# A change to a kernel

A Trainium2 kernel in raw Bass. Each change is traced through the code before it is run; then its result is given, and at the end why.

## The inputs

From the reference program:

~~~python
kernel_name = 'mk_prb_d1_jaxref_r8_34d001'
_drawn_inputs = setup_inputs
def setup_inputs(seed: int=0):
    np.random.seed(seed)
    _w = jnp.asarray
    def _L0_attn_setup():
        import jax, jax.numpy as jnp
        import numpy as np
        B, T, D = (1, 256, 512)
        H, G = (32, 8)
        HD = D // H
        REP = H // G
        KV_DIM = 2 * HD * G
        key = jax.random.key(seed)
        k0, k1, k2, k3 = jax.random.split(key, 4)
        x = jax.random.normal(k0, (B, T, D), dtype=jnp.float32)
        Wq = jax.random.normal(k1, (D, D), dtype=jnp.float32) * 0.02
        Wkv = jax.random.normal(k2, (D, KV_DIM), dtype=jnp.float32) * 0.02
        Wo = jax.random.normal(k3, (D, D), dtype=jnp.float32) * 0.02
        bo = jnp.zeros((D,), dtype=jnp.float32)
        return {'x': x, 'Wq': Wq, 'Wkv': Wkv, 'Wo': Wo, 'bo': bo}
    _L0_attn_in = _L0_attn_setup()
    def _L0_ffn_setup():
        import jax, jax.numpy as jnp
        import numpy as np
        H = 512
        I = 256
        E = 16
        TOPK = 4
        SI = 256
        key = jax.random.key(seed)
        ks = jax.random.split(key, 9)
        s = 0.02
        return {'hidden_states': jax.random.normal(ks[0], (2, 256, H), dtype=jnp.float32), 'gate_w': jax.random.normal(ks[1], (E, H), dtype=jnp.float32) * s, 'bias': jnp.zeros((E,), dtype=jnp.float32), 'Wg': jax.random.normal(ks[2], (E, I, H), dtype=jnp.float32) * s, 'Wu': jax.random.normal(ks[3], (E, I, H), dtype=jnp.float32) * s, 'Wd': jax.random.normal(ks[4], (E, H, I), dtype=jnp.float32) * s, 'Sg': jax.random.normal(ks[5], (SI, H), dtype=jnp.float32) * s, 'Su': jax.random.normal(ks[6], (SI, H), dtype=jnp.float32) * s, 'Sd': jax.random.normal(ks[7], (H, SI), dtype=jnp.float32) * s}
    _L0_ffn_in = _L0_ffn_setup()
    _d = {'L0_attn_x': _L0_attn_in['x'], 'L0_attn_Wq': _L0_attn_in['Wq'], 'L0_attn_Wkv': _L0_attn_in['Wkv'], 'L0_attn_Wo': _L0_attn_in['Wo'], 'L0_attn_bo': _L0_attn_in['bo'], 'L0_ffn_gate_w': _L0_ffn_in['gate_w'], 'L0_ffn_bias': _L0_ffn_in['bias'], 'L0_ffn_Wg': _L0_ffn_in['Wg'], 'L0_ffn_Wu': _L0_ffn_in['Wu'], 'L0_ffn_Wd': _L0_ffn_in['Wd'], 'L0_ffn_Sg': _L0_ffn_in['Sg'], 'L0_ffn_Su': _L0_ffn_in['Su'], 'L0_ffn_Sd': _L0_ffn_in['Sd']}
    _x0 = _d['L0_attn_x']
    _d['L0_attn_x'] = jax.random.normal(jax.random.fold_in(jax.random.key(seed), 1), (4, 256, 512), dtype=_x0.dtype)
    del _x0
    return _d
def setup_inputs(seed=0):
    import zlib
    import numpy as np
    out = dict(_drawn_inputs(seed))
    spreads = {'L0_attn_bo': (0.0, 0.1), 'L0_ffn_bias': (0.0, 0.53)}
    factors = {'L0_attn_Wq': 8.0,
     'L0_ffn_gate_w': 4.329,
     'L0_ffn_Wg': 3.313,
     'L0_ffn_Wu': 3.262,
     'L0_ffn_Wd': 3.241}
    for name, (base, spread) in spreads.items():
        noise = np.random.default_rng([zlib.crc32(name.encode()), seed]).standard_normal(out[name].shape)
        drawn = base * np.exp(spread * noise) if base else spread * noise
        out[name] = jnp.asarray(drawn.astype(out[name].dtype))
    for name, factor in factors.items():
        out[name] = (out[name] * factor).astype(out[name].dtype)
    return out
~~~

## The kernel

This version passes the check below. Parts that the changes do not touch are left out, as marked.

~~~python
from contextlib import ExitStack
import concourse.bass as bass
from concourse import mybir
F32 = mybir.dt.float32
F32R = mybir.dt.float32r
BF16 = mybir.dt.bfloat16
F16 = mybir.dt.float16
I32 = mybir.dt.int32
ALU = mybir.AluOpType
ACT = mybir.ActivationFunctionType
AX = mybir.AxisListType
P = 128
B, T, D = 4, 256, 512
NTOK = B * T
NT = NTOK // P
KD = D // P
H, G = 32, 8
HD = D // H
REP = H // G
QT = T // P
NE, TOPK, FI = 16, 4, 256
FK = FI // P
NSLOT = (TOPK * NTOK + (NE - TOPK) + NE * (P - 1)) // P
BESIDE = ((0, 1), (2,), (3,), (4, 5), (6,), (7, 8), (9,), (10, 11))
SPS = sum(len(s) for s in BESIDE)
assert B * SPS == NSLOT + 1 and SPS % 2 == 0
NCOL = 1 + NSLOT
WCOLS = KD * 2 * FI + FK * D
GUC = KD * 2 * FI
PARTS = (slice(0, GUC), slice(GUC, WCOLS))
HALVES = (slice(0, GUC // 2), slice(GUC // 2, GUC))
STEPS = HALVES + PARTS[1:]
VG = G * HD + NE
TERMS = ((0, 0), (1, 0), (2, 0), (0, 1), (1, 1), (0, 2))
QROWS = len(TERMS) * HD
MROWS = 2
VCOL = 3 * HD + 1
QF = H * HD // P
SCALE = HD ** -0.5
BIG = 1.0e30
EPS = 1e-5
class Steps:
    def __init__(self, eng, sem):
        self.eng, self.sem, self.n = eng, sem, 0
    def did(self, instruction):
        instruction.then_inc(self.sem, 1)
        self.n += 1
    def wait(self):
        self.eng.wait_ge(self.sem, self.n)
def block_program(nc, x, wqk, wvg, wo, bo, ebias, wexp, out):
    xn_rows = nc.dram_tensor("xn_rows", [NTOK + P, D], F32, kind="Internal").ap()
    q_parts = nc.dram_tensor("q_parts", [B, HD, 3, H, T], BF16, kind="Internal").ap()
    k_parts = nc.dram_tensor("k_parts", [3, G, HD, NTOK], BF16, kind="Internal").ap()
    ctx = ExitStack()
    with ctx:
        def sb(name, shape, dt):
            return ctx.enter_context(nc.sbuf_tensor(name, shape, dt))
        def sem(name):
            return ctx.enter_context(nc.semaphore(name))
        xn = sb("xn", [P, NT, D], F32)
        xT = sb("xT", [P, KD, NTOK], F32)
        wraw = sb("wraw", [P, 2, WCOLS], F32)
        wsplit = sb("wsplit", [P, 2, 2, WCOLS], F32R)
        wqk_sb = sb("wqk_sb", [P, KD, (H + G) * HD], F32)
        wo_sb = sb("wo_sb", [P, KD, D], F32)
        bo_sb = sb("bo_sb", [P, D], F32)
        ebias_sb = sb("ebias_sb", [P, NE], F32)
        stage = sb("stage", [P, 2 * QF * T], F32)
        parts = stage[:, 0:3 * QF * T // 2].bitcast(BF16).rearrange("p (c f t) -> p c f t", c=3, f=QF)
        rest = stage[:, 3 * QF * T // 2:3 * QF * T // 2 + T]
        q_pack = sb("q_pack", [P, H, T], BF16)
        k_pack = sb("k_pack", [P, G, T], BF16)
# ... lines 73 to 93 left out
        att = xflat[:, 3072:4096].rearrange("p (a d) -> p a d", a=QT)
# ... lines 95 to 106 left out
        ctxT = stage[:, 0:QT * D].rearrange("p (a k n) -> p a k n", a=QT, k=KD)
# ... lines 108 to 133 left out
        def as_bf16(a, cols):
            return a.bitcast(BF16)[:, 0:cols]
# ... lines 136 to 142 left out
        psum = ctx.enter_context(nc.psum_tensor("psum", [P, 8, 512], F32))
        def bank(i, cols=512):
            return psum[:, i, 0:cols]
        def sems(names):
            return [sem(n) for n in names.split()]
# ... lines 148 to 161 left out
        wvg_in, wqk_in, wo_in, small_in = sems("wvg_in wqk_in wo_in small_in")
# ... lines 163 to 167 left out
        y_out = [sem(f"y_out{i}") for i in range(2)]
        parts_out = [sem(f"parts_out{i}") for i in range(QF)]
        packed = [sem(f"packed{i}") for i in range(2)]
        def arrivals(e):
            return e // 2 + 1 + e % 2
        HALF_PACK = 6 * 16
        U1 = NT + 1
        GU, XT, DN, PV = 5, 6, 7, 4
        WO = (PV, 3)
        block = ctx.enter_context(nc.Block())
        def pack_half(eng, half, b):
            heads = slice(H // 2 * half, H // 2 * (half + 1))
            groups = slice(G // 2 * half, G // 2 * (half + 1))
            for part, (first, terms) in enumerate(((0, 3), (3, 2), (5, 1))):
                rows = slice(HD * first, HD * (first + terms))
                eng.dma_start(q_pack[rows, heads, :].rearrange("r h t -> r (h t)"),
                              q_parts[b, :, 0:terms, heads, :].rearrange("r c h t -> r c (h t)")).then_inc(packed[half], 16)
                eng.dma_start(k_pack[rows, groups, :].rearrange("r c t -> r (c t)"),
                              k_parts[part, 2 * b + half, :, :].rearrange("r (a n) -> r a n", a=1)
                              .broadcast_to([HD, terms, NTOK])).then_inc(packed[half], 16)
        def q_rows(b, f):
            return q_parts[b, :, :, P // HD * f:P // HD * (f + 1), :].rearrange("r c h t -> h r c t")
        @block.sync
        def _(sp):
# ... lines 192 to 195 left out
            sp.dma_start(ebias_sb[:, :], ebias.rearrange("(a n) -> a n", a=1).broadcast_to([P, NE])).then_inc(small_in, 16)
            sp.dma_start(bo_sb[:, :], bo.rearrange("(a n) -> a n", a=1).broadcast_to([P, D])).then_inc(small_in, 16)
            sp.dma_start(wqk_sb[:, :, :], wqk).then_inc(wqk_in, 16)
            def load_base(t):
                sp.dma_start(base[:, t % 2, :], x[t * P:(t + 1) * P, :]).then_inc(base_in[t % 2], 16)
# ... lines 201 to 232 left out
            def announce(part, e):
                sp.wait_ge(we_in[part][e % 2], 16 * arrivals(e))
                sp.sem_inc(w_ready[part], 1)
            def load(part, e):
                sp.wait_ge(w_low[part], (2 - part) * (e - 1))
                sp.dma_start(wraw[:, e % 2, PARTS[part]], wexp[e, :, PARTS[part]]).then_inc(we_in[part][e % 2], 16)
            sp.dma_start(wo_sb[:, :, :], wo).then_inc(wo_in, 16)
            announce(0, 1)
            for e in range(2, NE):
# ... lines 242 to 251 left out
        def _(pool):
# ... lines 253 to 286 left out
            half_rows = NTOK + P // 2
            pool.dma_start(out[NTOK:half_rows, :], bo_sb[0:P // 2, :]).then_inc(y_out[0], 16)
            pool.dma_start(out[half_rows:NTOK + P, :], bo_sb[P // 2:P, :]).then_inc(y_out[1], 16)
            pool.dma_start(xn_rows[NTOK:NTOK + P, :], bo_sb[:, :]).then_inc(att_out, 16)
            for k in range(TOPK):
                pool.wait_ge(cols_set, k + 1)
                for c in range(2):
                    nc.gpsimd.tensor_tensor(col_token[:, k, :, c], at_col[:, k],
                                            token_b[:, c, :].rearrange("p (t a) -> p t a", a=1).broadcast_to([P, NT, NCOL]),
                                            ALU.mult).then_inc(tokens_set, 1)
            for f in range(QF):
                pool.wait_ge(parts_out[f], 16)
            for k in range(TOPK):
                for c in range(3):
                    nc.gpsimd.tensor_tensor(col_gate3[:, k] if c == 2 else col_gate[:, k, :, c], at_col[:, k],
                                            gate3[:, c, :, k:k + 1].broadcast_to([P, NT, NCOL]), ALU.mult).then_inc(gates_set, 1)
            pool.wait_ge(att_out, 16)
            pool.wait_ge(gates_set, 3 * TOPK)
            pool.wait_ge(tab_ready, 1)
            pool.wait_ge(xn_stored, 16 * NT)
            def rows_of(s):
                return bass.IndirectOffsetOnAxis(ap=tab[:, s + 1, 0:1].bitcast(I32), axis=0)
            def gather(s, par, free):
                if free is not None:
                    pool.wait_ge(xt_ps, free)
                nc.gpsimd.indirect_dma_start(out=xg[:, par, :], out_offset=None, in_=xn_rows,
                                             in_offset=rows_of(s)).then_inc(xg_in[par], 16)
            def causal(b, g):
                pool.wait_ge(exp_done, G * b + g + 2)
                first = pexp[:, g % 2, 0:1024].rearrange("p (r q) -> p r q", r=REP)[:, :, 0:P]
                second = pexp[:, g % 2, 1024:1536].rearrange("p (r q) -> p r q", r=REP)
                for block_ in (first, second):
                    nc.gpsimd.affine_select(out=block_, in_=block_, compare_op=ALU.is_ge, fill=0.0, base=0,
                                            pattern=[[0, REP], [1, P]], channel_multiplier=-1).then_inc(masked, 1)
            def add_rows(b, j):
                s, par = SPS * b + (j - 1), 1 - j % 2
                pool.wait_ge(y_sb, s + 3)
                pool.wait_ge(y_out[1 - par], 8 * SPS * b + 16 * ((j + 1) // 2 + 1))
                if j == 0:
                    pool.wait_ge(att_out, 16 * b + 16)
                nc.gpsimd.indirect_dma_start(out=out, out_offset=rows_of(s), in_=ysb[:, par, :], in_offset=None,
                                             compute_op=ALU.add).then_inc(y_out[par], 16)
            def down_low(place, number):
                pool.wait_ge(w_high[1], number)
                nc.gpsimd.tensor_tensor(wsplit[:, place, 1, PARTS[1]], wraw[:, place, PARTS[1]],
                                        wsplit[:, place, 0, PARTS[1]].bitcast(F32), ALU.subtract).then_inc(w_low[1], 1)
            def down_low_of(s):
                number = pool.value_load(where[0:1, 2, s + 1:s + 2], min_val=0, max_val=NE)
                with pool.If(number > 0):
                    place = pool.value_load(where[0:1, 0, s + 1:s + 2], min_val=0, max_val=1)
                    down_low(bass.ds(place, 1), number)
                pool.end_ifs()
            def add_attention(b):
                pool.wait_ge(att_sb, QT * b + (QT + 1))
                pool.wait_ge(y_out[0], 8 * SPS * b + (8 * SPS + 16))
                pool.dma_start(out[T * b:T * (b + 1), :].rearrange("(t p) d -> p t d", p=P), att[:, :, :],
                               accum_op=ALU.add).then_inc(att_out, 16)
            def sequence(b, last):
                for g in range(G):
                    causal(b, g)
                    for j in BESIDE[g]:
                        if not (last and j + 3 >= SPS - 1):
                            gather(SPS * b + (j + 3), 1 - j % 2, SPS * b + (j + 2))
                        if not (last and j == SPS - 1):
                            down_low_of(SPS * b + j)
                        add_rows(b, j)
                add_attention(b)
            gather(0, 0, None)
            gather(1, 1, None)
            gather(2, 0, 1)
            down_low(0, 1)
            pool.wait_ge(att_out, 16)
            for each in stored:
                pool.wait_ge(each, 8 * NT)
            for b in range(B):
                sequence(b, b == B - 1)
            pool.wait_ge(att_out, 16 * B + 16)
        @block.scalar
        def _(act):
            S = nc.scalar.activation
            act.sem_inc(y_sb, 1)
            act.sem_inc(w_high[0], 1)
            act.wait_ge(sqrt_in, 1)
            S(sm[:, 1, :], sm[:, 0, :], ACT.Sqrt).then_inc(sqrt_done, 1)
            for t in range(NT):
                act.wait_ge(xnT_ps, t + 1)
                S(xT[:, :, t * P:(t + 1) * P], bank(t % 2).rearrange("p (k n) -> p k n", k=KD),
                  ACT.Copy).then_inc(xnT_sb, 1)
            for t in range(NT):
# ... lines 376 to 380 left out
            def high_part(n, f, src):
                act.wait_ge(proj_ps, n + 1)
                S(parts[:, 0, f, :], src, ACT.Copy).then_inc(hi_done, 1)
            for n in range(B + QF):
                if n == B:
                    act.wait_ge(we_in[0][1], 16)
# ... lines 387 to 389 left out
                    act.wait_ge(k_out, 16 * B)
                high_part(n, n % QF, bank(n % 4, T))
            def tanh(n, par):
                act.wait_ge(gu_ps, n + 1 - (n >= U1) if isinstance(n, int) else n)
                if not isinstance(n, int) or n >= 2:
                    act.wait_ge(z_done, n - 1)
                S(th[:, par, :], bank(GU, FI), ACT.Tanh, scale=0.5).then_inc(th_done, 1)
            def z_high(n, par, source=DN):
                act.wait_ge(zt_ps, n + 1)
                S(zT[:, par, 0, :, :], bank(source, FI).rearrange("p (k n) -> p k n", k=FK),
                  ACT.Copy).then_inc(zt_high, 1)
            def x_high(s, par):
                act.wait_ge(xt_ps, s + 1)
                S(xgT[:, par, 0, :, :], bank(XT).rearrange("p (k n) -> p k n", k=KD), ACT.Copy).then_inc(xt_high, 1)
            def weights_high(place, number, cols, part):
                act.wait_ge(w_ready[part], number)
                S(wsplit[:, place, 0, cols], wraw[:, place, cols], ACT.Copy).then_inc(w_high[part], 1)
            def slot_parts(s, par, more):
                if not more:
                    z_high(s + (U1 - 1), par)
                    return
                number = act.value_load(where[0:1, 2, s + 2:s + 3], min_val=0, max_val=NE)
                with act.If(number > 0):
                    place = act.value_load(where[0:1, 0, s + 2:s + 3], min_val=0, max_val=1)
                    x_high(s + 1, par)
                    z_high(s + (U1 - 1), par)
                    weights_high(bass.ds(place, 1), number, HALVES[0], 0)
                    weights_high(bass.ds(place, 1), number, HALVES[1], 0)
                with act.Else():
                    x_high(s + 1, par)
                    z_high(s + (U1 - 1), par)
                act.end_ifs()
            def down_high(s):
                number = act.value_load(where[0:1, 2, s + 1:s + 2], min_val=0, max_val=NE)
                with act.If(number > 0):
                    place = act.value_load(where[0:1, 0, s + 1:s + 2], min_val=0, max_val=1)
                    weights_high(bass.ds(place, 1), number, PARTS[1], 1)
                act.end_ifs()
            def y_evac(b, j):
                s, par = SPS * b + (j - 1), 1 - j % 2
                act.wait_ge(dn_ps, s + (U1 + 1))
                act.wait_ge(y_out[par], 8 * SPS * b + 16 * (j // 2 + 1))
                S(ysb[:, par, :], bank(DN), ACT.Copy, scale=tab[:, s + 1, 1:2]).then_inc(y_sb, 1)
            def xs_high_part(n):
                S(xgT[:, n % 2, 0, :, :], xT[:, :, n * P:(n + 1) * P], ACT.Copy).then_inc(xs_high, 1)
# ... lines 435 to 442 left out
            z_high(NT - 1, 1, XT)
            def minus_maxima(idx, half):
                act.wait_ge(nmT_ps, idx + 1)
                S(negmT[:, :], psum[0:MROWS * QT * H // 2, 3, 0:P], ACT.Copy).then_inc(nmT_sb, 1)
                act.wait_ge(nmT_sb, idx + 1)
                act.dma_start(q_pack[QROWS:QROWS + MROWS, H // 2 * half:H // 2 * (half + 1), :]
                              .rearrange("p h (q c) -> p (h q) c", q=QT),
                              negmT[:, :]).then_inc(nm_in, 16)
            minus_maxima(0, 0)
            for i, cols in enumerate(STEPS):
                if i == 2:
# ... lines 454 to 459 left out
            for each in stored:
                act.wait_ge(each, 8 * NT)
            def numerators(b, g):
                act.wait_ge(st_ps, G * b + g + 1)
                act.wait_ge(lo16_done, G * b + g + 1)
                S(pexp[:, g % 2, :], psum[:, 0:3, :].rearrange("p a n -> p (a n)"), ACT.Exp,
                  scale=SCALE).then_inc(exp_done, 1)
            def high16(b, g):
                act.wait_ge(masked, 2 * (G * b + g + 1))
                act.wait_ge(pv_ps, G * b + g + 1)
                S(phi[:, g % 2, :], pexp[:, g % 2, :], ACT.Copy).then_inc(hi16_done, 1)
            def context_evac(b):
                for qt in range(QT):
                    act.wait_ge(ct_ps, QT * b + qt + 1)
                    S(ctxT[:, qt, :, :], bank(qt).rearrange("p (k n) -> p k n", k=KD), ACT.Copy).then_inc(ct_sb, 1)
            def sequence(b, last):
                for g in range(G):
                    numerators(b, g)
                    if g % 4 == 3 and not last:
                        for f in (g // 2 - 1, g // 2):
                            act.wait_ge(parts_out[f], 16 * (b + 2))
                        pack_half(act, g // 4, b + 1)
                    if g < QF and not last:
                        high_part(QF * b + (B + QF + g), g, bank(3, T))
                    for j in BESIDE[g]:
                        s = SPS * b + j
                        slot_parts(s, 1 - j % 2, not (last and j + 1 >= SPS - 1))
                        if j == BESIDE[g][-1] and (g == 3 or g == 7 and not last):
                            minus_maxima(2 * b + (g // 4 + 1), 1 - g // 4)
                        if not (last and j == SPS - 1):
                            tanh(s + U1, j % 2)
                        if j == BESIDE[g][0]:
                            high16(b, g)
                        if j == BESIDE[g][0] and g < QF and not last:
                            act.wait_ge(lo_done, QF * b + (B + QF + g + 1))
                            act.dma_start(q_rows(b + 1, g), parts[:, :, g, :]).then_inc(parts_out[g], 16)
                        if not (last and j == SPS - 1):
                            down_high(s)
                        y_evac(b, j)
                if not last:
                    for f in range(QF):
                        act.wait_ge(parts_out[f], 16 * (b + 2))
                context_evac(b)
            for b in range(B):
                sequence(b, b == B - 1)
        @block.vector
        def _(dve):
            own = Steps(dve, dve_step)
            V = nc.vector
            def op(ins):
                own.did(ins)
                own.wait()
            dve.sem_inc(lo16_done, 2)
            dve.sem_inc(csum_done, 1)
            dve.sem_inc(att_sb, 1)
            own.did(V.memset(k_pack[QROWS:P, :, :], 1.0))
            own.did(V.memset(v_pack[:, :, :, 3 * HD:VCOL + 1], 1.0))
# ... lines 517 to 533 left out
            def over_experts(a):
                return a.rearrange("p (t a) -> p t a", a=1).broadcast_to([P, NT, NE])
# ... lines 536 to 546 left out
            def low_part(n, f, src):
                dve.wait_ge(hi_done, n + 1)
                if n:
                    dve.wait_ge(lo_done, n)
                op(V.tensor_tensor(rest, src, parts[:, 0, f, :], ALU.subtract))
                op(V.tensor_copy(parts[:, 1, f, :], rest))
                V.tensor_tensor(parts[:, 2, f, :], rest, parts[:, 1, f, :], ALU.subtract).then_inc(lo_done, 1)
# ... lines 554 to 579 left out
            def per_choice(a):
                return a.rearrange("p t (a e) -> p t a e", a=1).broadcast_to([P, NT, TOPK, NE])
# ... lines 582 to 668 left out
            def gated(n, par):
                dve.wait_ge(th_done, n + 1 - (n >= U1) if isinstance(n, int) else n)
                if not isinstance(n, int) or n:
                    dve.wait_ge(z_done, n)
                own.did(V.scalar_tensor_tensor(out=zh[:, :], in0=th[:, par, :], scalar=1.0, in1=bank(GU, FI),
                                               op0=ALU.add, op1=ALU.mult))
                own.wait()
                if not isinstance(n, int) or n >= 2:
                    dve.wait_ge(zt_ps, n - 1)
                V.scalar_tensor_tensor(out=zz[:, par, :], in0=zh[:, :], scalar=0.5, in1=psum[:, GU, FI:2 * FI],
                                       op0=ALU.mult, op1=ALU.mult).then_inc(z_done, 1)
# ... lines 680 to 689 left out
            def maxima(m, g):
                for qt in range(QT):
                    dve.wait_ge(max_ps, QT * m + qt + 1)
                    s_ = (psum[:, 1:3, :] if qt else psum[:, 0:1, :]).rearrange("p a (r n) -> p (a r) n", n=(qt + 1) * P)
                    V.tensor_reduce(negm[:, g // 4, 0, REP * (g % 4):REP * (g % 4) + REP, qt], s_, AX.X, ALU.max,
                                    negate=True).then_inc(negm_done, 1)
                if g % 4 == 3:
                    dve.wait_ge(negm_done, QT * (m + 1))
                    whole, remainder = (negm[:, g // 4, c].rearrange("p h q -> p (h q)") for c in range(MROWS))
                    op(V.tensor_copy(negm_b[:, :], whole))
                    V.tensor_tensor(remainder, whole, negm_b[:, :], ALU.subtract).then_inc(negm_split, 1)
# ... lines 701 to 729 left out
            def x_low(s, par):
                dve.wait_ge(xt_high, s + 1)
                V.tensor_tensor(xgT[:, par, 1, :, :], bank(XT).rearrange("p (k n) -> p k n", k=KD),
                                xgT[:, par, 0, :, :].bitcast(F32), ALU.subtract).then_inc(xt_sb, 1)
            def gu_low(place, number, half):
                dve.wait_ge(w_high[0], 2 * number + half)
                V.tensor_tensor(wsplit[:, place, 1, HALVES[half]], wraw[:, place, HALVES[half]],
                                wsplit[:, place, 0, HALVES[half]].bitcast(F32), ALU.subtract).then_inc(w_low[0], 1)
            def slot_parts(s, par, more):
                if not more:
                    z_low(s + (U1 - 1), par)
                    return
                number = dve.value_load(where[0:1, 2, s + 2:s + 3], min_val=0, max_val=NE)
                with dve.If(number > 0):
                    place = dve.value_load(where[0:1, 0, s + 2:s + 3], min_val=0, max_val=1)
                    x_low(s + 1, par)
                    z_low(s + (U1 - 1), par)
                    gu_low(bass.ds(place, 1), number, 0)
                    gu_low(bass.ds(place, 1), number, 1)
                with dve.Else():
                    x_low(s + 1, par)
                    z_low(s + (U1 - 1), par)
                dve.end_ifs()
            def low16(b, g):
                dve.wait_ge(hi16_done, G * b + g + 1)
                V.tensor_tensor(plo[:, g % 2, :], pexp[:, g % 2, :], phi[:, g % 2, :], ALU.subtract).then_inc(lo16_done, 1)
            def context(b, g):
                i = G * b + g
                dve.wait_ge(pv_ps, i + 3)
                sums = bank(PV, QT * REP * VCOL).rearrange("p (c n) -> p c n", c=QT * REP)
                own.did(V.reciprocal(den[:, :], sums[:, :, VCOL - 1]))
                V.tensor_reduce(csum[:, :, :], sums[:, :, 0:3 * HD].rearrange("p c (j d) -> p c d j", j=3), AX.X,
                                ALU.add).then_inc(csum_done, 1)
                own.wait()
                dve.wait_ge(csum_done, i + 2)
                V.tensor_tensor(ctxs[:, :, g * REP * HD:(g + 1) * REP * HD].rearrange("p a (r d) -> p a r d", r=REP),
                                csum[:, :, :].rearrange("p (a r) d -> p a r d", a=QT),
                                den[:, :].rearrange("p (a r c) -> p a r c", a=QT, c=1).broadcast_to([P, QT, REP, HD]),
                                ALU.mult).then_inc(ctx_done, 1)
                dve.wait_ge(ctx_done, i + 1)
            def attention_out(b):
                for qt in range(QT):
                    dve.wait_ge(wo_ps, QT * b + qt + 1)
                    if qt == 0:
                        dve.wait_ge(att_out, 16 * b + 16)
                    V.tensor_tensor(att[:, qt, :], bank(WO[qt]), bo_sb[:, :], ALU.add).then_inc(att_sb, 1)
            def sequence(b, last):
                for g in range(G):
                    if g < QF and not last:
                        low_part(QF * b + (B + QF + g), g, bank(3, T))
                    for j in BESIDE[g]:
                        s = SPS * b + j
                        slot_parts(s, 1 - j % 2, not (last and j + 1 >= SPS - 1))
                        if not (last and j == SPS - 1):
                            gated(s + U1, j % 2)
                        if j == BESIDE[g][0] and not (last and g >= 4):
                            maxima(G * b + (g + 4), (g + 4) % G)
                        if j == BESIDE[g][0]:
                            if g:
                                context(b, g - 1)
                            low16(b, g)
                    if g == G - 1:
                        context(b, g)
                attention_out(b)
            gu_low(0, 1, 0)
            gu_low(0, 1, 1)
            x_low(0, 0)
            for b in range(B):
                sequence(b, b == B - 1)
        @block.tensor
        def _(pe):
            MM, TR = nc.tensor.matmul, nc.tensor.transpose
            pe.sem_inc(pv_ps, 2)
            pe.wait_ge(const_ready, 1)
            for t in range(NT):
                pe.wait_ge(xn_ready, t + 1)
                if t >= 2:
                    pe.wait_ge(xnT_sb, t - 1)
                for k in range(KD):
                    last = TR(psum[:, t % 2, k * P:(k + 1) * P], xn[:, t, k * P:(k + 1) * P], ident[:, :])
                last.then_inc(xnT_ps, 1)
            pe.wait_ge(wvg_in, 16)
            for t in range(NT):
                pe.wait_ge(xnT_sb, t + 1)
                if t >= 2:
                    pe.wait_ge(vg_done, t - 1)
                for k in range(KD):
                    last = MM(bank(2 + t % 2, VG), xT[:, k, t * P:(t + 1) * P], wvg_sb[:, k, :], start=k == 0,
                              stop=k == KD - 1)
                last.then_inc(vg_ps, 1)
            def project(dst, first, col):
                for k in range(KD):
                    last = MM(dst, wqk_sb[:, k, col:col + P],
                              xT[:, k, first:first + T], start=k == 0, stop=k == KD - 1)
                last.then_inc(proj_ps, 1)
            pe.wait_ge(wqk_in, 16)
            pe.wait_ge(vg_done, NT)
            for n in range(B + QF):
                if n >= 4:
                    pe.wait_ge(lo_done, n - 3)
                if n < B:
                    project(bank(n % 4, T), n * T, QF * P)
                else:
                    project(bank(n % 4, T), 0, (n - B) * P)
            pe.wait_ge(const_ready, 2)
            pe.wait_ge(mask_ready, 1)
            MM(bank(PV, NT * NE), before_b[:, :], mask16[:, :, :].rearrange("p t e -> p (t e)"), start=True, stop=False,
               skip_group_check=True)
            for i in range(NT - 1):
# ... lines 839 to 856 left out
            def gate_up(par, place):
                split_product(bank(GU), lambda a, k: xgT[:, par, a, k, :], place, 0, KD).then_inc(gu_ps, 1)
            def z_transpose(n, par, to=DN):
                pe.wait_ge(z_done, n + 1)
                for k in range(FK):
                    last = TR(psum[:, to, k * P:(k + 1) * P], zz[:, par, k * P:(k + 1) * P], ident[:, :])
                last.then_inc(zt_ps, 1)
            def down(n, par, place):
                pe.wait_ge(zt_sb, n + 1)
                split_product(bank(DN), lambda a, k: zT[:, par, a, k, :], place, GUC, FK).then_inc(dn_ps, 1)
            def scores_for_max(b, m, g, lo_count=None):
                if lo_count is not None:
                    pe.wait_ge(lo_done, lo_count)
                for qt in range(QT):
                    keys = (qt + 1) * P
                    for r in range(REP):
                        MM(psum[:, qt * (1 + r // 2), (r % (REP // (qt + 1))) * keys:(r % (REP // (qt + 1)) + 1) * keys],
                           q_pack[0:QROWS, REP * g + r, qt * P:(qt + 1) * P], k_pack[0:QROWS, g, 0:keys],
                           start=r % (REP // (qt + 1)) == 0, stop=False, skip_group_check=True)
                    for half in range(qt + 1):
                        heads = REP // (qt + 1)
                        last = MM(psum[:, qt + half, :].rearrange("p (r n) -> p r n", r=heads)[:, :, qt * P:(qt + 1) * P],
                                  ident_b[:, :], mask_b[:, :].rearrange("p (a n) -> p a n", a=1).broadcast_to([P, heads, P]),
                                  start=False, stop=True, skip_group_check=True)
                    last.then_inc(max_ps, 1)
            def maxima_transpose(steps, half):
                pe.wait_ge(negm_split, steps // 4)
                TR(psum[0:MROWS * QT * H // 2, 3, 0:P], negm[:, half].rearrange("p c h q -> p (c h q)"),
                   ident[:, :]).then_inc(nmT_ps, 1)
            pe.wait_ge(ws_low, 2)
            for n in range(NT):
# ... lines 888 to 891 left out
                if n % 2:
                    if n == 1:
                        pe.wait_ge(lo_done, B + QF)
                        pe.wait_ge(packed[0], HALF_PACK)
                    else:
# ... lines 897 to 906 left out
                if n == 5:
                    pe.wait_ge(tab_ready, 1)
                    pe.wait_ge(gates_set, 3 * TOPK)
                    for c in range(2):
                        for m in range(NT * TOPK):
                            src = (col_gate[:, m // NT, m % NT].rearrange("p c n -> p (c n)") if c == 0 else
                                   col_gate3[:, m // NT, m % NT, :])
                            last = MM(psum[:, PV, (2 + 2 * c) * NCOL:(4 + c) * NCOL], at_row[:, m // NT, m % NT, :], src,
                                      start=False, stop=m == NT * TOPK - 1, skip_group_check=True)
                    last.then_inc(table_ps, 1)
                if n:
# ... lines 918 to 920 left out
                    down(n - 1, (n - 1) % 2, 0)
            maxima_transpose(4, 0)
            z_transpose(NT - 1, 1, XT)
            pe.wait_ge(shared_done, NT - 1)
            down(NT - 1, 1, 0)
            def scores(b, g, max_steps):
                h0 = REP * g
                pe.wait_ge(exp_done, G * b + g + 1)
                pe.wait_ge(negm_done, 2 * max_steps)
                if g % 4 == 0:
                    pe.wait_ge(nm_in, 16 * (2 * b + g // 4 + 1))
                if g == 0:
                    pe.wait_ge(att_sb, QT * b + 1)
                rows = slice(0, QROWS + MROWS)
                for pr in range(2):
                    MM(psum[:, pr, :], k_pack[rows, g, 0:P], q_pack[rows, h0 + 2 * pr:h0 + 2 * pr + 2, :],
                       start=True, stop=True)
                MM(psum[:, 2, :], k_pack[rows, g, P:T], q_pack[rows, h0:h0 + REP, P:T],
                   start=True, stop=True).then_inc(st_ps, 1)
            def weighted(b, g):
                i = G * b + g
                pe.wait_ge(lo16_done, i + 3)
                pe.wait_ge(csum_done, i + 1)
                for qt in range(QT):
                    for r in range(REP):
                        c = (qt * REP + r) * VCOL
                        parts = [(p_, kt) for kt in range(qt + 1) for p_ in (phi, plo)]
                        for m, (p_, kt) in enumerate(parts):
                            col = r * T + qt * P if kt == 0 else 2 * 512 + r * P
                            last = MM(psum[:, PV, c:c + VCOL], p_[:, g % 2, col:col + P],
                                      v_pack[:, QT * (g % B) + kt, 2 * b + g // B, 0:VCOL],
                                      start=m == 0, stop=m == len(parts) - 1, skip_group_check=True)
                last.then_inc(pv_ps, 1)
            def output_projection(b, nm_count):
                pe.wait_ge(ctx_done, G * (b + 1))
                pe.wait_ge(exp_done, G * (b + 1) + 1)
                for qt in range(QT):
                    for k in range(KD):
                        last = TR(psum[:, qt, k * P:(k + 1) * P], ctxs[:, qt, k * P:(k + 1) * P], ident[:, :])
                    last.then_inc(ct_ps, 1)
                pe.wait_ge(nmT_sb, nm_count)
                if b == 0:
                    pe.wait_ge(wo_in, 16)
                for qt in range(QT):
                    pe.wait_ge(ct_sb, QT * b + qt + 1)
                    for k in range(KD):
                        last = MM(bank(WO[qt]), ctxT[:, qt, k, :], wo_sb[:, k, :], start=k == 0, stop=k == KD - 1)
                    last.then_inc(wo_ps, 1)
            def rows_transpose(s, par, count):
                pe.wait_ge(xg_in[par], count)
                if not isinstance(s, int) or s:
                    pe.wait_ge(xt_sb, s)
                for k in range(KD):
                    last = TR(psum[:, XT, k * P:(k + 1) * P], xg[:, par, k * P:(k + 1) * P], ident[:, :])
                last.then_inc(xt_ps, 1)
            pe.wait_ge(slots_known, 1)
            rows_transpose(0, 0, 16)
            pe.wait_ge(v_ready, 1)
            pe.wait_ge(shared_done, NT)
            def sequence(b, last):
                s0 = SPS * b
                def expert_of(s):
                    return (pe.value_load(where[0:1, 0, s + 1:s + 2], min_val=0, max_val=1),
                            pe.value_load(where[0:1, 1, s + 1:s + 2], min_val=1, max_val=NE))
                prev = expert_of(s0 - 1)
                for g in range(G):
                    scores(b, g, G * b + (min(g + 4, G) if last else g + 4))
                    if g < QF and not last:
                        project(bank(3, T), T * (b + 1), g * P)
                    for j in BESIDE[g]:
                        s, first = s0 + j, j == BESIDE[g][0]
                        real = not (last and j == SPS - 1)
                        if real:
                            place, number = expert_of(s)
                        if not (last and j + 1 >= SPS - 1):
                            rows_transpose(s + 1, 1 - j % 2, 8 * SPS * b + 16 * ((j + 1) // 2 + 1))
                        pe.wait_ge(y_sb, s + 1)
                        z_transpose(s + (U1 - 1), 1 - j % 2)
                        if j == BESIDE[g][-1] and (g == 3 or g == 7 and not last):
                            maxima_transpose(G * b + (g + 5), 1 - g // 4)
                        if real:
                            pe.wait_ge(w_low[0], 2 * number)
                            pe.wait_ge(xt_sb, s + 1)
                            gate_up(j % 2, place)
                        if first and not (last and g >= 4):
                            pe.wait_ge(exp_done, G * b + g + 2)
                            half = 1 - g // 4
                            if g % 4 == 0:
                                pe.wait_ge(packed[half], HALF_PACK * (b + 2 - half))
                            scores_for_max(b, G * b + (g + 4), (g + 4) % G,
                                           QF * b + (B + QF + g + 1) if g < QF and not last else None)
                        pe.wait_ge(w_low[1], prev[1])
                        down(s + (U1 - 1), 1 - j % 2, prev[0])
                        if first:
                            if g:
                                weighted(b, g - 1)
                        elif g == G - 1:
                            weighted(b, g)
                        if real:
                            prev = place, number
                output_projection(b, 2 * b + (2 if last else 3))
            for b in range(B):
                sequence(b, b == B - 1)
def kernel(**inputs):
    import concourse.bacc as bacc
    import numpy as np
    from concourse.bass_utils import run_bass_kernel_spmd
    a = {name: np.asarray(v) for name, v in inputs.items()}
    def by_rows(w):
        return w.reshape(-1, P, w.shape[-1]).transpose(1, 0, 2)
    kv = a["L0_attn_Wkv"].reshape(D, G, 2, HD)
    wk, wv = kv[:, :, 0].reshape(D, G * HD), kv[:, :, 1].reshape(D, G * HD)
    gate = np.concatenate([a["L0_ffn_Wg"], a["L0_ffn_Sg"][None]])
    up = np.concatenate([a["L0_ffn_Wu"], a["L0_ffn_Su"][None]])
    down = np.concatenate([a["L0_ffn_Wd"], a["L0_ffn_Sd"][None]])
    gu = np.concatenate([gate.transpose(0, 2, 1), up.transpose(0, 2, 1)], axis=2)
    gu = gu.reshape(NE + 1, KD, P, 2 * FI).transpose(0, 2, 1, 3).reshape(NE + 1, P, GUC)
    dn = down.transpose(0, 2, 1).reshape(NE + 1, FK, P, D).transpose(0, 2, 1, 3).reshape(NE + 1, P, FK * D)
    laid = {
        "x": a["L0_attn_x"].reshape(NTOK, D),
        "wqk": by_rows(np.concatenate([a["L0_attn_Wq"], wk], axis=1)),
        "wvg": by_rows(np.concatenate([wv, a["L0_ffn_gate_w"].T], axis=1)),
        "wo": by_rows(a["L0_attn_Wo"]),
        "bo": a["L0_attn_bo"],
        "ebias": a["L0_ffn_bias"],
        "wexp": np.concatenate([gu, dn], axis=2),
    }
    laid = {name: np.ascontiguousarray(v) for name, v in laid.items()}
    nc = bacc.Bacc("TRN2", target_bir_lowering=False, num_devices=1)
    args = [nc.dram_tensor(name, v.shape, mybir.dt.from_np(v.dtype), kind="ExternalInput").ap() for name, v in laid.items()]
    out = nc.dram_tensor("out", (NTOK + P, D), F32, kind="ExternalOutput").ap()
    block_program(nc, *args, out)
    result = run_bass_kernel_spmd(nc, [laid], core_ids=[0])
    return result.results[0]["out"][:NTOK].reshape(B, T, D)
~~~

## The check

Each version is built for the chip and then run in the instruction-level simulator with its race detector on. The run must end, and the outputs must be finite and agree with the reference within bounds. A version can fail by a data race, a semaphore race, a deadlock, NaN or inf, wrong values, a read of memory that it has not written, or a refusal by the build. The simulator fills memory that was never written with NaN and refuses most reads of bytes that still belong to an earlier tile.

## Change 1, to the kernel above

~~~diff
--- before.py
+++ after.py
@@ -24,6 +24,8 @@
 BESIDE = ((0, 1), (2,), (3,), (4, 5), (6,), (7, 8), (9,), (10, 11))
 SPS = sum(len(s) for s in BESIDE)
 assert B * SPS == NSLOT + 1 and SPS % 2 == 0
+TAIL = tuple((g,) for g in range(G - 1)) + (tuple(range(G - 1, SPS)),)
+CTX_AT = SPS - 3
 NCOL = 1 + NSLOT
 WCOLS = KD * 2 * FI + FK * D
 GUC = KD * 2 * FI
@@ -324,6 +326,8 @@
                 pool.wait_ge(y_out[1 - par], 8 * SPS * b + 16 * ((j + 1) // 2 + 1))
                 if j == 0:
                     pool.wait_ge(att_out, 16 * b + 16)
+                if b == B - 1 and j > CTX_AT:
+                    pool.wait_ge(att_out, 16 * (B + j - CTX_AT))
                 nc.gpsimd.indirect_dma_start(out=out, out_offset=rows_of(s), in_=ysb[:, par, :], in_offset=None,
                                              compute_op=ALU.add).then_inc(y_out[par], 16)
             def down_low(place, number):
@@ -336,6 +340,11 @@
                     place = pool.value_load(where[0:1, 0, s + 1:s + 2], min_val=0, max_val=1)
                     down_low(bass.ds(place, 1), number)
                 pool.end_ifs()
+            def add_half(b, qt, s):
+                pool.wait_ge(att_sb, QT * b + (qt + 2))
+                pool.wait_ge(y_out[s % 2], 16 * ((s + 1) // 2 + 2))
+                pool.dma_start(out[T * b + qt * P:T * b + (qt + 1) * P, :], att[:, qt, :],
+                               accum_op=ALU.add).then_inc(att_out, 16)
             def add_attention(b):
                 pool.wait_ge(att_sb, QT * b + (QT + 1))
                 pool.wait_ge(y_out[0], 8 * SPS * b + (8 * SPS + 16))
@@ -344,13 +353,16 @@
             def sequence(b, last):
                 for g in range(G):
                     causal(b, g)
-                    for j in BESIDE[g]:
+                    for j in (TAIL if last else BESIDE)[g]:
                         if not (last and j + 3 >= SPS - 1):
                             gather(SPS * b + (j + 3), 1 - j % 2, SPS * b + (j + 2))
                         if not (last and j == SPS - 1):
                             down_low_of(SPS * b + j)
                         add_rows(b, j)
-                add_attention(b)
+                        if last and CTX_AT <= j < CTX_AT + QT:
+                            add_half(b, j - CTX_AT, SPS * b + (j - 1))
+                if not last:
+                    add_attention(b)
             gather(0, 0, None)
             gather(1, 1, None)
             gather(2, 0, 1)
@@ -360,7 +372,8 @@
                 pool.wait_ge(each, 8 * NT)
             for b in range(B):
                 sequence(b, b == B - 1)
-            pool.wait_ge(att_out, 16 * B + 16)
+            pool.wait_ge(att_out, 16 * B + 32)
+            pool.wait_ge(y_out[0], 8 * SPS * B + 16)
         @block.scalar
         def _(act):
             S = nc.scalar.activation
@@ -473,6 +486,7 @@
                     act.wait_ge(ct_ps, QT * b + qt + 1)
                     S(ctxT[:, qt, :, :], bank(qt).rearrange("p (k n) -> p k n", k=KD), ACT.Copy).then_inc(ct_sb, 1)
             def sequence(b, last):
+                beside = TAIL if last else BESIDE
                 for g in range(G):
                     numerators(b, g)
                     if g % 4 == 3 and not last:
@@ -481,25 +495,27 @@
                         pack_half(act, g // 4, b + 1)
                     if g < QF and not last:
                         high_part(QF * b + (B + QF + g), g, bank(3, T))
-                    for j in BESIDE[g]:
+                    for j in beside[g]:
                         s = SPS * b + j
                         slot_parts(s, 1 - j % 2, not (last and j + 1 >= SPS - 1))
-                        if j == BESIDE[g][-1] and (g == 3 or g == 7 and not last):
+                        if j == beside[g][-1] and (g == 3 or g == 7 and not last):
                             minus_maxima(2 * b + (g // 4 + 1), 1 - g // 4)
                         if not (last and j == SPS - 1):
                             tanh(s + U1, j % 2)
-                        if j == BESIDE[g][0]:
+                        if j == beside[g][0]:
                             high16(b, g)
-                        if j == BESIDE[g][0] and g < QF and not last:
+                        if j == beside[g][0] and g < QF and not last:
                             act.wait_ge(lo_done, QF * b + (B + QF + g + 1))
                             act.dma_start(q_rows(b + 1, g), parts[:, :, g, :]).then_inc(parts_out[g], 16)
                         if not (last and j == SPS - 1):
                             down_high(s)
+                        if last and j == CTX_AT:
+                            context_evac(b)
                         y_evac(b, j)
                 if not last:
                     for f in range(QF):
                         act.wait_ge(parts_out[f], 16 * (b + 2))
-                context_evac(b)
+                    context_evac(b)
             for b in range(B):
                 sequence(b, b == B - 1)
         @block.vector
@@ -767,30 +783,36 @@
                                 den[:, :].rearrange("p (a r c) -> p a r c", a=QT, c=1).broadcast_to([P, QT, REP, HD]),
                                 ALU.mult).then_inc(ctx_done, 1)
                 dve.wait_ge(ctx_done, i + 1)
-            def attention_out(b):
-                for qt in range(QT):
-                    dve.wait_ge(wo_ps, QT * b + qt + 1)
-                    if qt == 0:
-                        dve.wait_ge(att_out, 16 * b + 16)
-                    V.tensor_tensor(att[:, qt, :], bank(WO[qt]), bo_sb[:, :], ALU.add).then_inc(att_sb, 1)
+            def attention_half(b, qt):
+                dve.wait_ge(wo_ps, QT * b + qt + 1)
+                if qt == 0:
+                    dve.wait_ge(att_out, 16 * b + 16)
+                V.tensor_tensor(att[:, qt, :], bank(WO[qt]), bo_sb[:, :], ALU.add).then_inc(att_sb, 1)
             def sequence(b, last):
+                beside = TAIL if last else BESIDE
                 for g in range(G):
                     if g < QF and not last:
                         low_part(QF * b + (B + QF + g), g, bank(3, T))
-                    for j in BESIDE[g]:
+                    for j in beside[g]:
                         s = SPS * b + j
                         slot_parts(s, 1 - j % 2, not (last and j + 1 >= SPS - 1))
+                        if last and j == CTX_AT:
+                            context(b, g)
+                        if last and j > CTX_AT:
+                            attention_half(b, j - CTX_AT - 1)
                         if not (last and j == SPS - 1):
                             gated(s + U1, j % 2)
-                        if j == BESIDE[g][0] and not (last and g >= 4):
+                        if j == beside[g][0] and not (last and g >= 4):
                             maxima(G * b + (g + 4), (g + 4) % G)
-                        if j == BESIDE[g][0]:
+                        if j == beside[g][0]:
                             if g:
                                 context(b, g - 1)
                             low16(b, g)
-                    if g == G - 1:
+                    if g == G - 1 and not last:
                         context(b, g)
-                attention_out(b)
+                if not last:
+                    for qt in range(QT):
+                        attention_half(b, qt)
             gu_low(0, 1, 0)
             gu_low(0, 1, 1)
             x_low(0, 0)
@@ -951,21 +973,18 @@
                                       v_pack[:, QT * (g % B) + kt, 2 * b + g // B, 0:VCOL],
                                       start=m == 0, stop=m == len(parts) - 1, skip_group_check=True)
                 last.then_inc(pv_ps, 1)
-            def output_projection(b, nm_count):
+            def context_transposes(b):
                 pe.wait_ge(ctx_done, G * (b + 1))
                 pe.wait_ge(exp_done, G * (b + 1) + 1)
                 for qt in range(QT):
                     for k in range(KD):
                         last = TR(psum[:, qt, k * P:(k + 1) * P], ctxs[:, qt, k * P:(k + 1) * P], ident[:, :])
                     last.then_inc(ct_ps, 1)
-                pe.wait_ge(nmT_sb, nm_count)
-                if b == 0:
-                    pe.wait_ge(wo_in, 16)
-                for qt in range(QT):
-                    pe.wait_ge(ct_sb, QT * b + qt + 1)
-                    for k in range(KD):
-                        last = MM(bank(WO[qt]), ctxT[:, qt, k, :], wo_sb[:, k, :], start=k == 0, stop=k == KD - 1)
-                    last.then_inc(wo_ps, 1)
+            def project_out(b, qt):
+                pe.wait_ge(ct_sb, QT * b + qt + 1)
+                for k in range(KD):
+                    last = MM(bank(WO[qt]), ctxT[:, qt, k, :], wo_sb[:, k, :], start=k == 0, stop=k == KD - 1)
+                last.then_inc(wo_ps, 1)
             def rows_transpose(s, par, count):
                 pe.wait_ge(xg_in[par], count)
                 if not isinstance(s, int) or s:
@@ -983,12 +1002,13 @@
                     return (pe.value_load(where[0:1, 0, s + 1:s + 2], min_val=0, max_val=1),
                             pe.value_load(where[0:1, 1, s + 1:s + 2], min_val=1, max_val=NE))
                 prev = expert_of(s0 - 1)
+                beside = TAIL if last else BESIDE
                 for g in range(G):
                     scores(b, g, G * b + (min(g + 4, G) if last else g + 4))
                     if g < QF and not last:
                         project(bank(3, T), T * (b + 1), g * P)
-                    for j in BESIDE[g]:
-                        s, first = s0 + j, j == BESIDE[g][0]
+                    for j in beside[g]:
+                        s, first = s0 + j, j == beside[g][0]
                         real = not (last and j == SPS - 1)
                         if real:
                             place, number = expert_of(s)
@@ -996,7 +1016,7 @@
                             rows_transpose(s + 1, 1 - j % 2, 8 * SPS * b + 16 * ((j + 1) // 2 + 1))
                         pe.wait_ge(y_sb, s + 1)
                         z_transpose(s + (U1 - 1), 1 - j % 2)
-                        if j == BESIDE[g][-1] and (g == 3 or g == 7 and not last):
+                        if j == beside[g][-1] and (g == 3 or g == 7 and not last):
                             maxima_transpose(G * b + (g + 5), 1 - g // 4)
                         if real:
                             pe.wait_ge(w_low[0], 2 * number)
@@ -1009,16 +1029,29 @@
                                 pe.wait_ge(packed[half], HALF_PACK * (b + 2 - half))
                             scores_for_max(b, G * b + (g + 4), (g + 4) % G,
                                            QF * b + (B + QF + g + 1) if g < QF and not last else None)
+                        if last and j == CTX_AT:
+                            context_transposes(b)
+                        if last and j == SPS - 1:
+                            pe.wait_ge(nmT_sb, 2 * b + 2)
+                            project_out(b, 1)
                         pe.wait_ge(w_low[1], prev[1])
                         down(s + (U1 - 1), 1 - j % 2, prev[0])
                         if first:
                             if g:
                                 weighted(b, g - 1)
-                        elif g == G - 1:
+                        elif g == G - 1 and j == beside[g][1]:
                             weighted(b, g)
+                        if last and j == CTX_AT:
+                            project_out(b, 0)
                         if real:
                             prev = place, number
-                output_projection(b, 2 * b + (2 if last else 3))
+                if not last:
+                    context_transposes(b)
+                    pe.wait_ge(nmT_sb, 2 * b + 3)
+                    if b == 0:
+                        pe.wait_ge(wo_in, 16)
+                    for qt in range(QT):
+                        project_out(b, qt)
             for b in range(B):
                 sequence(b, b == B - 1)
 def kernel(**inputs):
~~~

### Trace

1. The hunks, in order.
- Constants: `TAIL` = (0,),(1,),(2,),(3,),(4,),(5,),(6,),(7,8,9,10,11); `CTX_AT` = 12-3 = 9.
- Pool `add_rows`: an extra `att_out` wait for b=3, j=10 and 11.
- Pool `add_half`: a DMA of one half of `att` into `out`, with waits on `att_sb` and `y_out`.
- Pool `sequence` and its end: the TAIL schedule, `add_half` at j=9 and 10, and final waits on `att_out` and `y_out[0]`.
- ACT `sequence`: `beside`, and `context_evac` (banks 0 and 1 to `ctxT`) moved to j=9 before `y_evac`.
- DVE: `attention_half` (banks 4 and 3 to `att`) at j=10 and 11; `context(b,7)` at j=9.
- PE: `output_projection` split into `context_transposes` (banks 0, 1) and `project_out` (banks 4, 3).
- PE `sequence`: `beside`, `weighted(b,7)` at `beside[g][1]`, transposes at j=9, projections at j=9 and 11.

2. Constants. NSLOT = 6140//128 = 47 and SPS = 12, so b=3 covers s=36..47, with s=47 not real. TAIL visits each j in 0..11 once and in order, so slot counters keep their values. What changes is which j lies beside which g: BESIDE[3] = (4,5) becomes (3,), BESIDE[0] = (0,1) becomes (0,), BESIDE[5] = (7,8) becomes (5,).

3. Pool `add_rows`. `att_out` has one early increment of 16 plus one per `add_attention` for b=0,1,2, giving 64. `add_half` at j=9 brings 80 and at j=10 brings 96. The wait at j=10 is 16*(4+10-9) = 80 and at j=11 is 96. Each is the exact total at that point, and the half was issued earlier on the same queue.

4. Pool `add_half`. At j=9, s=44: `y_out[0]` must reach 16*(22+2) = 384. `y_out[0]` starts with 16 and gains 16 whenever par = 1-j%2 = 0, that is on odd j. Before b=3 there were 18, giving 304; j=1,3,5,7,9 bring it to 384. This is the newest accumulate. At j=10, s=45: `y_out[1]` needs 16*(23+2) = 400; 304 plus j=0,2,4,6,8,10 gives 400. An accumulating DMA beside another on the same bytes loses writes, by the Trainium skill's page on DMA, and these waits separate them. The final waits, 96 and 8*12*4+16 = 400, also match: 304 plus six odd j.

5. The tail on DVE and PE. Does `context(3,7)` at j=9 have its input? It waits `pv_ps` for 31+3 = 34. The initial 2 plus 32 calls of `weighted` is 34, the last issued by PE at j=8. That call waits `lo16_done` 34, reached by `low16(3,7)` at DVE j=7, and `csum_done` 32, reached by `context(3,6)` at j=7. `ctx_done` 32 then releases `context_transposes` on PE at j=9. DVE first needs `z_low`, fed by `z_transpose`, which PE issued earlier in j=9. No cycle appears in these lines; the body of `z_low` is left out.

6. Banks 0 and 1 were last read by `numerators(3,7)`, covered by `exp_done` 33. Bank 4 was read by `context(3,7)`, covered by `ctx_done` 32. Bank 3 was read by ACT in `minus_maxima(7,·)`, covered by `nmT_sb` 2*3+2 = 8, the exact count for indices 0..7. The `ctxT` writes precede the matmuls through `ct_sb` 7 and 8. `attention_half(3,0)` waits `att_out` 64, so the DMA that last read `att` has landed. The operands are those of the old functions.

7. ACT at j=9: `context_evac` waits `ct_ps` 8, which PE raises before its `down`; `y_evac` follows. PE's `project_out(3,0)` waits `ct_sb` 7, raised by ACT before `y_evac`. This closes.

8. Now the single-slot groups. Two of the PE conditions in one j body that depend on `beside[g]` are looked at here. Printed order:
`if j == beside[g][-1] and (g == 3 or ...): maxima_transpose(G * b + (g + 5), 1 - g // 4)`
then `gate_up`, then
`if first and not (last and g >= 4): ... scores_for_max(b, G * b + (g + 4), ...)`.
Under BESIDE, g=3 has first j=4 and last j=5: the scores are issued at j=4 and the transpose at j=5. Under TAIL, j=3 is both first and last. Does the transpose then need scores not yet issued?

9. With b=3, g=3: `maxima_transpose(32, 1)` does `pe.wait_ge(negm_split, 32 // 4)`, a wait for 8. `negm_split` rises in `maxima` only when g%4 == 3, after `dve.wait_ge(negm_done, QT * (m + 1))`. The calls run over m=0..3 before the sequences (the first transpose is `maxima_transpose(4, 0)`, waiting for 1), then m = 8b+g+4. Splits occur at m=3,7,...,31, so m=31 is the eighth. m=31 is `maxima(31, 7)`, issued by DVE at b=3, g=3.

10. `maxima(31, 7)` waits `max_ps` for 2*31+0+1 = 63 and then 64. Those two increments come from `scores_for_max(3, 31, 7, None)`, which PE issues in the same j=3 body after `maxima_transpose`. PE is still at `negm_split` 8 with the count at 7. The wait cannot be passed on PE's own instruction stream, so the scores never start.

11. Could another engine release it? ACT at g=3, j=3 reaches `minus_maxima(7, 1)` and waits `nmT_ps` 8, which that same transpose would raise, before `tanh`. DVE reaches `gated(48, 1)` and waits for `th_done`, which needs `tanh`, which needs `gu_ps` from `gate_up`, also behind PE's wait. No printed line adds an eighth split. Some set-up lines are left out, but an extra initial increment would also let the earlier transposes read maxima that are not yet split.

12. Check against the earlier sequences: b=0, g=3 has `first` at j=4, giving m=7 and split 2, then the transpose at j=5 waits (0+8)//4 = 2. This works, and confirms the counting. At g=7 for b<3, j=10 precedes j=11 in the same way. In b=3, g=7 has no transpose, so g=3 is the only broken place.

13. Weighing. The end-of-batch counts (`att_out`, `y_out`, `ctx_done`, `wo_ps`) all agree, and no unguarded memory access was found. The one fault is certain on every schedule: in the last batch, g=3, PE waits for a split of maxima whose scores it issues only afterwards. It is met before any of the new tail work. The forecast is a hang with PE, ACT and DVE all waiting.

Verdict before the run: it deadlocks (chance of passing: 2 in 100).

### Result

The version deadlocked.

~~~text
DeadlockException: Deadlock detected!
simulate(): machine quiescent with 8 timeline(s) still parked — deadlock:
  Core 0: DVE waits for ACT, ACT waits for PE, PE waits for DVE.
  The program has branches, so an instruction said to be still to come may never run.
  Core 0: DVE is stuck at I-12405 (EventSemaphore, just before kernel.py:689): th_done (Sem126) is 47 and must be >= 48. ACT I-7599 (Activation, kernel.py:409) would add 1, but comes 3 instructions after I-7594, where ACT is stuck; 7 more instructions would add to it.
  Core 0: ACT is stuck at I-7594 (Activation, kernel.py:459): nmT_ps (Sem151) is 7 and must be >= 8. PE I-19715 (Matmult, kernel.py:906) would add 1, but PE is stuck at it.
  Core 0: PE is stuck at I-19715 (Matmult, kernel.py:906): negm_split (Sem150) is 7 and must be >= 8. DVE I-12417 (TensorTensor, kernel.py:716) would add 1, but comes 7 instructions after I-12405, where DVE is stuck.
  Core 0: PL is stuck at I-2639 (EventSemaphore, just before kernel.py:331): y_sb (Sem132) is 40 and must be >= 41. ACT I-7645 (Activation, kernel.py:445) would add 1, but comes 18 instructions after I-7594, where ACT is stuck; 8 more instructions would add to it.
  Core 0: SP is stuck at I-20932 (EventSemaphore): barrier_Pool_Activation_PE_DVE_SP_release (Sem97) is 0 and must be >= 1. PL I-20935 (EventSemaphore) would add 4, but comes 128 instructions after I-2639, where PL is stuck.
~~~

## Trying a fix

Steps 8 to 11 found this: PE's `negm_split` wait (7 of 8) precedes the `scores_for_max(3, 31, 7, None)` that leads to the eighth split; ACT's `nmT_ps` and DVE's `th_done` 47 close the cycle. PE must issue the transpose after the scores, and ACT must issue `tanh` before `minus_maxima`.

~~~diff
--- before.py
+++ after.py
@@ -499,8 +499,8 @@
                         s = SPS * b + j
                         slot_parts(s, 1 - j % 2, not (last and j + 1 >= SPS - 1))
+                        if not (last and j == SPS - 1):
+                            tanh(s + U1, j % 2)
                         if j == beside[g][-1] and (g == 3 or g == 7 and not last):
                             minus_maxima(2 * b + (g // 4 + 1), 1 - g // 4)
-                        if not (last and j == SPS - 1):
-                            tanh(s + U1, j % 2)
                         if j == beside[g][0]:
                             high16(b, g)
@@ -1017,6 +1017,4 @@
                         pe.wait_ge(y_sb, s + 1)
                         z_transpose(s + (U1 - 1), 1 - j % 2)
-                        if j == beside[g][-1] and (g == 3 or g == 7 and not last):
-                            maxima_transpose(G * b + (g + 5), 1 - g // 4)
                         if real:
                             pe.wait_ge(w_low[0], 2 * number)
@@ -1030,4 +1028,6 @@
                             scores_for_max(b, G * b + (g + 4), (g + 4) % G,
                                            QF * b + (B + QF + g + 1) if g < QF and not last else None)
+                        if j == beside[g][-1] and (g == 3 or g == 7 and not last):
+                            maxima_transpose(G * b + (g + 5), 1 - g // 4)
                         if last and j == CTX_AT:
                             context_transposes(b)
~~~

At the lone slot, `gate_up` releases `tanh`, then `gated`; the scores already issued let `maxima(31, 7)` raise the eighth split, so the transpose and `minus_maxima` follow before `scores(3, 4)` needs `nm_in` 128. No count changes. In the other batches both calls move later inside the same slot, where nothing waits for them earlier. Bank 3 has no new user between. The remaining risk is a fault in the tail, which this run never reached. Chance of passing: 87 in 100.

The patched version passed the check.

The pass confirms that the ring is gone and that the tail beyond it runs clean in the simulator; the patched version was not run on a chip. The patch cures the fault and keeps `TAIL` whole. It gives up an early issue in batches 0 to 2, whose two-slot groups had no fault: there too the transpose now stands behind `gate_up` and `minus_maxima` behind `tanh`. Neither move was run alone. The "must" for ACT in the try is too strong: with PE's order mended, `maxima` issued before `gated` on DVE would also open the ring by the printed waits, but that order was not run.

## Why change 1 failed

An engine's stream blocks at its wait, so nothing that the same stream issues after that wait can satisfy it, directly or through another engine. The rule comes from the code. Before the change `BESIDE[3] = (4, 5)` protected these lines: the scores went out at j=4 and the transpose at j=5.

A chip would hang too; the Trainium skill's page on debugging hangs lists an unsatisfiable set of semaphore waits as a cause.

The trace in hindsight. Steps 8 to 11 decided it, step 9 by counting seven splits before the eighth is asked for.

The statement that m=0..3 run before the sequences rests on left-out lines; the printed count of `negm_split` supports it. The remark in step 5 about `z_low` also rests on left-out lines. The result settles the doubt in step 11 about an extra initial increment. The failing run did not reach the tail counts of steps 3 to 7; the patched version leaves those waits alone, and it passed.

To carry over. When a schedule table is changed so that a group holds one slot, check every pair of actions keyed to the group's first and last slot: in one loop body their printed order must still put the producer before the wait, on each engine in the chain.
